# A change to a kernel

A Trainium2 kernel in raw Bass. Each change is traced through the code before it is run; then its result is given, and at the end why.

## The inputs

From the reference program:

~~~python
kernel_name = 'mk_adj_preln_d1_adj_r2_506873'
_drawn_inputs = setup_inputs
def setup_inputs(seed: int=0):
    np.random.seed(seed)
    _w = jnp.asarray
    def _rec_inputs():
        import jax
        import jax.numpy as jnp
        _gk = jax.random.key(seed)
        x = -0.000125 + 0.9999 * jax.random.normal(jax.random.fold_in(_gk, 1), (64, 128, 512), jnp.float32)
        _w = (1.0 + jnp.arange(128, dtype=jnp.float32)) ** (-0.5)
        _w = _w / _w.mean()
        _pij = jnp.clip(0.03125 * _w[:, None] * _w[None, :], 0.0, 1.0)
        _a = jax.random.uniform(jax.random.fold_in(_gk, 2), (128, 128)) < _pij
        adj = _a.astype(jnp.int32)
        return (x, adj)
    x, adj = _rec_inputs()
    def _L0_gnn_setup():
        import jax, jax.numpy as jnp
        import numpy as np
        B, N, E, H = (64, 256, 512, 16)
        DH = E // H
        key = jax.random.key(seed)
        ks = jax.random.split(key, 5)
        x = jax.random.normal(ks[0], (B, N, E), dtype=jnp.float32)
        Wqkv = jax.random.normal(ks[1], (E, 3 * E), dtype=jnp.float32) * 0.02
        bqkv = jnp.zeros((3 * E,), dtype=jnp.float32)
        Wproj = jax.random.normal(ks[2], (E, E), dtype=jnp.float32) * 0.02
        bproj = jnp.zeros((E,), dtype=jnp.float32)
        adj = jax.random.randint(ks[3], (N, N), 0, 2, dtype=jnp.int32)
        return {'x': x, 'Wqkv': Wqkv, 'bqkv': bqkv, 'Wproj': Wproj, 'bproj': bproj, 'adj': adj}
    _L0_gnn_all = _L0_gnn_setup()
    _L0_gnn_in = {k: v for k, v in _L0_gnn_all.items() if k in ('Wqkv', 'bqkv', 'Wproj', 'bproj')}
    del _L0_gnn_all
    return {'x': x, 'adj': adj, 'L0_gnn_Wqkv': _L0_gnn_in['Wqkv'], 'L0_gnn_bqkv': _L0_gnn_in['bqkv'], 'L0_gnn_Wproj': _L0_gnn_in['Wproj'], 'L0_gnn_bproj': _L0_gnn_in['bproj']}
def setup_inputs(seed=0):
    import zlib
    import numpy as np
    out = dict(_drawn_inputs(seed))
    spreads = {'L0_gnn_bqkv': (0.0, 0.1), 'L0_gnn_bproj': (0.0, 0.1)}
    factors = {}
    for name, (base, spread) in spreads.items():
        noise = np.random.default_rng([zlib.crc32(name.encode()), seed]).standard_normal(out[name].shape)
        drawn = base * np.exp(spread * noise) if base else spread * noise
        out[name] = jnp.asarray(drawn.astype(out[name].dtype))
    for name, factor in factors.items():
        out[name] = (out[name] * factor).astype(out[name].dtype)
    return out
~~~

## The kernel

This version passes the check below. Parts that the changes do not touch are left out, as marked.

~~~python
from contextlib import ExitStack
import concourse.bass as bass
from concourse import mybir
F32 = mybir.dt.float32
F32R = mybir.dt.float32r
I32 = mybir.dt.int32
ALU = mybir.AluOpType
ACT = mybir.ActivationFunctionType
AX_X = mybir.AxisListType.X
P = 128
HEADS = 16
EPS = 1e-5
MASKED = 2.0 ** 126
GROUP = 4
QUADRANT = 32
UNROLL = 2
def wait(engine, semaphore, value):
    if isinstance(value, int) and value <= 0:
        return
    engine.wait_ge(semaphore, value)
def graph_attention_block(nc, x, adj, w_qkv, b_qk_columns, b_v_columns, w_proj, b_proj, out):
    BATCHES, N, E = x.shape
    GROUPS = BATCHES // GROUP
    CHUNKS = E // P
    HPC = HEADS // CHUNKS
    DH = E // HEADS
    SCALE = float(DH) ** -0.5
    assert N == P and DH == QUADRANT and CHUNKS == GROUP and GROUPS % UNROLL == 0
    with ExitStack() as ctx:
        def sb(name, shape, dt=F32):
            return ctx.enter_context(nc.sbuf_tensor(name, shape, dt))
        def bank(name):
            return ctx.enter_context(nc.psum_tensor(name, [P, 512], F32))
        def sem(name):
            return ctx.enter_context(nc.semaphore(name))
# ... lines 36 to 39 left out
        bqk = sb("bqk", [P, 2 * CHUNKS])
# ... lines 41 to 45 left out
        x_in = sb("x_in", [P, 2, E])
# ... lines 47 to 52 left out
        q_pairs = sb("q_pairs", [P, 2, CHUNKS, 2, GROUP * N], F32R)
        kt = sb("kt", [P, 2, CHUNKS, GROUP * N])
        v = sb("v", [P, 2 * GROUP, E])
        kdiag_hi = sb("kdiag_hi", [P, CHUNKS, 2, 2, N], F32R)
        kdiag_lo = sb("kdiag_lo", [P, CHUNKS, 2, 2, N], F32R)
# ... lines 58 to 61 left out
        pt = sb("pt", [P, CHUNKS, HPC * N])
        yt_hi = sb("yt_hi", [P, CHUNKS, N], F32R)
        yt_lo = sb("yt_lo", [P, CHUNKS, N], F32R)
        residual = sb("residual", [P, 2, E])
        ps_scores = [bank("ps_scores0"), bank("ps_scores1")]
        ps_pt = [bank("ps_pt0"), bank("ps_pt1")]
        ps_qk = bank("ps_qk")
        ps_vo = bank("ps_vo")
        ps_ht = bank("ps_ht")
        ps_yt = bank("ps_yt")
        def q_bank(attention):
            return ps_qk if attention else ps_scores[0]
        def ht_bank(i, t):
            return (ps_ht, ps_yt, ps_vo, ps_pt[0])[t] if isinstance(i, int) and i == 0 else ps_ht
# ... lines 76 to 81 left out
        zeroed = sem("zeroed")
# ... lines 83 to 89 left out
        stats_ready = sem("stats_ready")
# ... lines 91 to 98 left out
        kt_ready = sem("kt_ready")
        q_in_psum = sem("q_in_psum")
        q_hi_ready = sem("q_hi_ready")
        q_ready = sem("q_ready")
        v_in_psum = sem("v_in_psum")
        v_ready = sem("v_ready")
        kdiag_hi_ready = sem("kdiag_hi_ready")
        kdiag_shifted_ready = sem("kdiag_shifted_ready")
        kdiag_ready = sem("kdiag_ready")
        scores_in_psum = sem("scores_in_psum")
        scores_masked = sem("scores_masked")
# ... lines 110 to 114 left out
        pt_ready = sem("pt_ready")
        pv_done = sem("pv_done")
        yt_hi_ready = sem("yt_hi_ready")
        yt_ready = sem("yt_ready")
        proj_in_psum = sem("proj_in_psum")
        res_biased = sem("res_biased")
        out_ready = sem("out_ready")
        def part(w, n):
            return w[:, :, n * E:(n + 1) * E]
# ... lines 124 to 129 left out
        W_K, W_Q, W_V, W_PROJ = range(4)
        pieces = [(W_K, slice(0, P)), (W_Q, slice(0, P)), (W_V, slice(0, E)),
                  (W_K, slice(P, E)), (W_Q, slice(P, E)), (W_PROJ, slice(0, E))]
        K_FIRST, Q_FIRST, V_ALL, K_REST, Q_REST, PROJ_ALL = range(6)
        adj_int = pt[:, 0, 0:P].bitcast(I32)
        def x_arrival(i, t):
            slot = t % 2
            if isinstance(i, int) and i == 0:
                return (x_in[:, slot, :], x_loaded[slot], 16) if t < 2 else (residual[:, slot, :], early_x_loaded[slot], 16)
            return x_in[:, slot, :], x_loaded[slot], 16 * (2 * i + t // 2)
        HALF = P // 2
        def half(jj):
            return slice(HALF * jj, HALF * (jj + 1))
        def spread(j, shifted):
            quadrant = (j + 2) % 4 if shifted else j
            return slice(QUADRANT * quadrant, QUADRANT * (quadrant + 1)), j // 2, j % 2
        def by_head(tile):
            return tile.rearrange("p (h n) -> p h n", h=HPC)
        def pipeline(engine, step, attention_step):
            first, last = 3, GROUPS - 1
            turns = (last - first + 1) // UNROLL
            for i in range(first):
                for t in range(GROUP):
                    step(i, t, i % 2, i < GROUPS, 1 <= i, 2 <= i, i == 2 and t == 0)
            with engine.Fori(first, first + turns * UNROLL, UNROLL) as base:
                for u in range(UNROLL):
                    for t in range(GROUP):
                        step(base + u, t, (first + u) % 2, True, True, True, False)
            for i in range(first + turns * UNROLL, GROUPS + 1):
                for t in range(GROUP):
                    step(i, t, i % 2, i < GROUPS, True, True, False)
            for t in range(GROUP):
                attention_step(GROUPS + 1, t, (GROUPS + 1) % 2)
        def has_next(i, t):
            return not isinstance(i, int) or 0 <= 4 * (i - 2) + t + 1 < BATCHES
        def group_steps(i, t):
            return 4 * (i - 1) if t < GROUP - 1 else 4 * i
        block = ctx.enter_context(nc.Block())
        @block.sync
        def _(sp):
            def load_x(i, t):
                f = 4 * i + t
                tile, loaded, _ = x_arrival(i, t)
                if not (isinstance(i, int) and i == 0):
                    sp.wait_ge(ht_in_psum, f - 1)
                sp.dma_start(tile, x[bass.ds(f, 1)].rearrange("b n e -> (b n) e")).then_inc(loaded, 16)
            def store(b, slot):
                sp.wait_ge(out_ready, b + 1)
                sp.dma_start(out[bass.ds(b, 1)].rearrange("b n e -> (b n) e"), residual[:, slot, :]).then_inc(stored[slot], 16)
            def load_weights(n):
                source = w_proj if n == W_PROJ else w_qkv[:, (E, 0, 2 * E)[n]:(2 * E, E, 3 * E)[n]]
                sp.dma_start(weights[n][0], source.rearrange("(k p) n -> p k n", p=P)).then_inc(w_loaded[n], 16)
# ... lines 182 to 185 left out
            sp.dma_start(adj_int, adj).then_inc(consts_loaded, 16)
            sp.dma_start(bqk[:, :], b_qk_columns).then_inc(consts_loaded, 16)
            sp.dma_start(bv[:, :], b_v_columns).then_inc(consts_loaded, 16)
            sp.dma_start(out_bias[:, :], b_proj.to_broadcast([P, E])).then_inc(consts_loaded, 16)
            load_weights(W_V)
            load_weights(W_PROJ)
            def step(i, t, par, front, middle, attention, opening):
                slot = t % 2
                if front and not (isinstance(i, int) and i == 0):
                    load_x(i, t)
                if attention:
                    a = 4 * (i - 2) + t
                    earlier = isinstance(i, int) and i == 2 and t < 2
                    if not earlier:
                        store(a - 2, slot)
                        sp.wait_ge(stored[slot], 16 * (2 * (i - 2) + t // 2))
                    sp.dma_start(residual[:, slot, :], x[bass.ds(a, 1)].rearrange("b n e -> (b n) e")).then_inc(res_loaded[slot], 16)
            pipeline(sp, step, lambda i, t, par: step(i, t, par, False, False, True, False))
            for b in (BATCHES - 2, BATCHES - 1):
                store(b, b % 2)
            for slot in range(2):
                sp.wait_ge(stored[slot], 16 * (BATCHES // 2))
        @block.gpsimd
        def _(pool):
            nc.gpsimd.memset(identity[:, :], 0.0).then_inc(zeroed, 1)
            nc.gpsimd.memset(minus_half[:, :], -0.5).then_inc(zeroed, 1)
            pool.wait_ge(zeroed, 2)
            nc.gpsimd.affine_select(out=identity[:, :], in_=identity[:, :], compare_op=ALU.not_equal, fill=1.0, base=0,
                                    pattern=[[-1, P]], channel_multiplier=1).then_inc(identity_ready, 1)
            nc.gpsimd.memset(kdiag_hi[:, :, :, :, :].bitcast(F32), 0.0).then_inc(zeroed, 1)
            nc.gpsimd.memset(kdiag_lo[:, :, :, :, :].bitcast(F32), 0.0).then_inc(zeroed, 1)
            def inverse_std(f, slot):
                pool.wait_ge(eps_added, f + 1)
                nc.gpsimd.tensor_tensor(rstd[:, slot, :], var_eps[:, slot, :], minus_half[:, :], ALU.pow).then_inc(rstd_ready, 1)
            def bias_residual(i, t):
                slot = t % 2
                pool.wait_ge(res_loaded[slot], 16 * (2 * (i - 2) + t // 2 + 1))
                pool.wait_ge(out_bias_ready, 1)
                nc.gpsimd.tensor_tensor(residual[:, slot, :], residual[:, slot, :], out_bias[:, :],
                                        ALU.add).then_inc(res_biased, 1)
            def normalise_probs(a, c):
                pool.wait_ge(inv_sum_ready, 4 * a + c + 1)
                heads = slice(HPC * c, HPC * (c + 1))
                nc.gpsimd.tensor_tensor(by_head(probs[:, c, :]), by_head(probs[:, c, :]),
                                        inv_sum[:, heads].unsqueeze(2).to_broadcast([P, HPC, N]),
                                        ALU.mult).then_inc(probs_ready, 1)
            def step(i, t, par, front, middle, attention, opening):
                a = 4 * (i - 2) + t
                if attention:
                    if not opening:
                        bias_residual(i, t)
                    normalise_probs(a, 0)
                if front:
                    inverse_std(4 * i + t, t % 2)
                if attention:
                    normalise_probs(a, 1)
                    normalise_probs(a, 2)
                    normalise_probs(a, 3)
                    if opening:
                        bias_residual(i, t)
            def attention_step(i, t, par):
                a = 4 * (i - 2) + t
                for c in range(CHUNKS):
                    normalise_probs(a, c)
                bias_residual(i, t)
            pipeline(pool, step, attention_step)
        @block.scalar
        def _(act):
            def split_high(piece):
                n, columns = pieces[piece]
                act.wait_ge(w_loaded[n], 16)
                stage, high, _ = weights[n]
                nc.scalar.activation(high[:, :, columns], stage[:, :, columns], ACT.Copy).then_inc(w_hi_ready, 1)
            def exp_chunk(a, c):
                act.wait_ge(neg_max_ready, 4 * a + c + 1)
                for h in range(HPC * c, HPC * (c + 1)):
                    tile = probs[:, c, N * (h % HPC):N * (h % HPC + 1)]
                    last = nc.scalar.activation(tile, tile, ACT.Exp, bias=neg_max[:, h:h + 1], scale=-1.0, accum_out=row_sum[:, h:h + 1])
                last.then_inc(exp_ready, 1)
            def keep_v(m, i, t, par):
                act.wait_ge(v_in_psum, m + 1)
                wait(act, pv_done, 16 * (i - 2))
                nc.scalar.activation(v[:, GROUP * (1 - par) + t, :], ps_vo[:, :], ACT.Copy).then_inc(v_ready, 1)
            def pt_chunk(a, c):
                act.wait_ge(pt_in_psum, 4 * a + c + 1)
                wait(act, pv_done, 4 * a)
                nc.scalar.activation(pt[:, c, :], ps_pt[c % 2][:, :], ACT.Copy).then_inc(pt_ready, 1)
            def spread_shifted(a, i, t, par, quadrants, first):
                npar, nt = (par if t < 3 else 1 - par, (t + 1) % GROUP)
                if first:
                    wait(act, scores_in_psum, 4 * (a + 1))
                    act.wait_ge(zeroed, 4)
                    act.wait_ge(kt_ready, group_steps(i, t))
                for j in quadrants:
                    rows, jj, block = spread(j, True)
                    nc.scalar.activation(kdiag_hi[rows, :, jj, block, :],
                                         kt[QUADRANT * j:QUADRANT * (j + 1), npar, :, N * nt:N * (nt + 1)],
                                         ACT.Copy).then_inc(kdiag_shifted_ready, 1)
            def yt_high(a):
                act.wait_ge(pv_done, 4 * (a + 1))
                wait(act, proj_in_psum, a)
                nc.scalar.activation(yt_hi[:, :, :], ps_yt[:, :].rearrange("p (c n) -> p c n", c=CHUNKS),
                                     ACT.Copy).then_inc(yt_hi_ready, 1)
            def step(i, t, par, front, middle, attention, opening):
                f, m, a = 4 * i + t, 4 * (i - 1) + t, 4 * (i - 2) + t
                if attention:
                    exp_chunk(a, 0)
                if middle:
                    if isinstance(i, int) and i == 1 and t == 0:
                        act.wait_ge(consts_loaded, 64)
                    act.wait_ge(k_in_psum, m + 1)
                    wait(act, kdiag_ready, 16 * (i - 2))
                    nc.scalar.activation(kt[:, 1 - par, t, :], ps_qk[:, :], ACT.Identity,
                                         bias=bqk[:, CHUNKS + t:CHUNKS + t + 1]).then_inc(kt_ready, 1)
                if attention:
                    exp_chunk(a, 1)
                    exp_chunk(a, 2)
                    exp_chunk(a, 3)
                    pt_chunk(a, 0)
                if has_next(i, t):
                    spread_shifted(a, i, t, par, (0, 1), True)
                if attention:
                    pt_chunk(a, 1)
                if has_next(i, t):
                    spread_shifted(a, i, t, par, (2, 3), False)
                if middle:
                    act.wait_ge(q_in_psum, m + 1)
                    wait(act, scores_in_psum, 16 * (i - 2))
                    for jj in range(2):
                        nc.scalar.activation(q_pairs[half(jj), 1 - par, t, jj, :], q_bank(attention)[half(jj), :], ACT.Identity,
                                             bias=bqk[half(jj), t:t + 1]).then_inc(q_hi_ready, 1)
                if attention:
                    pt_chunk(a, 2)
                    pt_chunk(a, 3)
                if front:
                    act.wait_ge(ht_in_psum, f + 1)
                    wait(act, v_in_psum, 4 * (i - 1))
                    nc.scalar.activation(ht_hi[:, par, :, N * t:N * (t + 1)], ht_bank(i, t)[:, :].rearrange("p (k n) -> p k n", k=CHUNKS),
                                         ACT.Relu).then_inc(ht_hi_ready, 1)
                if attention:
                    yt_high(a)
                if middle:
                    keep_v(m, i, t, par)
                if isinstance(i, int):
                    for piece in {(0, 1): (K_FIRST,), (0, 2): (Q_FIRST,), (0, 3): (V_ALL, K_REST, Q_REST),
                                  (1, 0): (PROJ_ALL,)}.get((i, t), ()):
                        split_high(piece)
            def attention_step(i, t, par):
                a = 4 * (i - 2) + t
                exp_chunk(a, 0)
                if t > 0:
                    yt_high(a - 1)
                exp_chunk(a, 1)
                exp_chunk(a, 2)
                exp_chunk(a, 3)
                if has_next(i, t):
                    spread_shifted(a, i, t, par, (0, 1), True)
                pt_chunk(a, 0)
                if has_next(i, t):
                    spread_shifted(a, i, t, par, (2, 3), False)
                pt_chunk(a, 1)
                pt_chunk(a, 2)
                pt_chunk(a, 3)
            pipeline(act, step, attention_step)
            yt_high(BATCHES - 1)
        @block.vector
        def _(dve):
            def row_stats(i, t):
                tile, loaded, count = x_arrival(i, t)
                dve.wait_ge(loaded, count)
                nc.vector.bn_stats(stats[:, :], tile).then_inc(stats_ready, 1)
            def moments(f, slot):
                nc.vector.bn_aggr(mean_var[:, slot, :], stats[:, :]).then_inc(moments_ready, 1)
                dve.wait_ge(moments_ready, f + 1)
                nc.vector.tensor_scalar(var_eps[:, slot, :], mean_var[:, slot, 1:2], EPS, None, ALU.add).then_inc(eps_added, 1)
            def normalise(i, t):
                f, slot = 4 * i + t, t % 2
                dve.wait_ge(rstd_ready, f + 1)
                rows = x_arrival(i, t)[0]
                nc.vector.tensor_scalar(rows, rows, mean_var[:, slot, 0:1], rstd[:, slot, :],
                                        ALU.subtract, ALU.mult).then_inc(normed_ready, 1)
            def split_low(piece):
                n, columns = pieces[piece]
                dve.wait_ge(w_hi_ready, piece + 1)
                stage, high, low = weights[n]
                nc.vector.tensor_tensor(low[:, :, columns], stage[:, :, columns], high[:, :, columns].bitcast(F32),
                                        ALU.subtract).then_inc(w_ready, 1)
            def low_ht(i, t, par):
                f = 4 * i + t
                dve.wait_ge(ht_hi_ready, f + 1)
                nc.vector.scalar_tensor_tensor(out=ht_lo[:, par, :, N * t:N * (t + 1)],
                                               in0=ht_bank(i, t)[:, :].rearrange("p (k n) -> p k n", k=CHUNKS), scalar=0.0,
                                               in1=ht_hi[:, par, :, N * t:N * (t + 1)].bitcast(F32),
                                               op0=ALU.max, op1=ALU.subtract).then_inc(ht_ready, 1)
            def widen_bv():
                dve.wait_ge(consts_loaded, 64)
                wide = bv[:, :].unsqueeze(2).to_broadcast([P, CHUNKS, P])
                nc.vector.tensor_copy(yt_hi[:, :, :], wide).then_inc(bv_wide_ready, 1)
                dve.wait_ge(bv_wide_ready, 1)
                nc.vector.tensor_tensor(yt_lo[:, :, :], wide, yt_hi[:, :, :].bitcast(F32), ALU.subtract).then_inc(bv_wide_ready, 1)
            def make_out_bias():
                dve.wait_ge(bv_projected, 1)
                nc.vector.tensor_tensor(out_bias[:, :], ps_yt[:, :], out_bias[:, :], ALU.add).then_inc(out_bias_ready, 1)
            def make_mask():
                dve.wait_ge(consts_loaded, 64)
                dve.wait_ge(identity_ready, 1)
                nc.vector.tensor_tensor(mask_bias[:, :], adj_int, identity[:, :], ALU.add).then_inc(mask_step, 1)
                dve.wait_ge(mask_step, 1)
                nc.vector.tensor_scalar(mask_bias[:, :], mask_bias[:, :], 0.0, None, ALU.is_gt).then_inc(mask_step, 1)
                dve.wait_ge(mask_step, 2)
                nc.vector.tensor_scalar(mask_bias[:, :], mask_bias[:, :], 1.0, -MASKED, ALU.subtract, ALU.mult).then_inc(mask_step, 1)
                dve.wait_ge(mask_step, 3)
            def masked_max(a, c):
                dve.wait_ge(scores_in_psum, 4 * a + c + 1)
                wait(dve, pt_in_psum, 4 * a + c - 3)
                nc.vector.scalar_tensor_tensor(out=by_head(probs[:, c, :]), in0=by_head(ps_scores[c % 2][:, :]), scalar=-SCALE,
                                               in1=mask_bias[:, :].unsqueeze(1).to_broadcast([P, HPC, N]),
                                               op0=ALU.mult, op1=ALU.add).then_inc(scores_masked, 1)
                heads = slice(HPC * c, HPC * (c + 1))
                dve.wait_ge(scores_masked, 4 * a + c + 1)
                nc.vector.tensor_reduce(neg_max[:, heads], by_head(probs[:, c, :]), AX_X, ALU.min).then_inc(neg_max_ready, 1)
            def invert_sum(a, c):
                heads = slice(HPC * c, HPC * (c + 1))
                dve.wait_ge(exp_ready, 4 * a + c + 1)
                nc.vector.reciprocal(inv_sum[:, heads], row_sum[:, heads]).then_inc(inv_sum_ready, 1)
            def add_residual(b, slot):
                dve.wait_ge(proj_in_psum, b + 1)
                dve.wait_ge(res_biased, b + 1)
                nc.vector.tensor_tensor(residual[:, slot, :], ps_vo[:, :], residual[:, slot, :], ALU.add).then_inc(out_ready, 1)
            def spread_high(a, i, t, par):
                npar, nt = (par if t < 3 else 1 - par, (t + 1) % GROUP)
                dve.wait_ge(kt_ready, group_steps(i, t))
                wait(dve, scores_in_psum, 4 * (a + 1))
                dve.wait_ge(zeroed, 4)
                for j in range(HPC):
                    rows, jj, block = spread(j, False)
                    nc.vector.tensor_copy(kdiag_hi[rows, :, jj, block, :],
                                          kt[rows, npar, :, N * nt:N * (nt + 1)]).then_inc(kdiag_hi_ready, 1)
            def spread_low(a, t, par):
                npar, nt = (par if t < 3 else 1 - par, (t + 1) % GROUP)
                for j in range(HPC):
                    rows, jj, block = spread(j, False)
                    dve.wait_ge(kdiag_hi_ready, 4 * (a + 1) + j + 1)
                    nc.vector.tensor_tensor(kdiag_lo[rows, :, jj, block, :], kt[rows, npar, :, N * nt:N * (nt + 1)],
                                            kdiag_hi[rows, :, jj, block, :].bitcast(F32),
                                            ALU.subtract).then_inc(kdiag_ready, 1)
            def yt_low(a):
                dve.wait_ge(yt_hi_ready, a + 1)
                nc.vector.tensor_tensor(yt_lo[:, :, :], ps_yt[:, :].rearrange("p (c n) -> p c n", c=CHUNKS),
                                        yt_hi[:, :, :].bitcast(F32), ALU.subtract).then_inc(yt_ready, 1)
            def first_front():
                def rows(t):
                    row_stats(0, t)
                    dve.wait_ge(stats_ready, t + 1)
                    moments(t, t % 2)
                rows(0)
                rows(1)
                normalise(0, 0)
                rows(2)
                normalise(0, 1)
                rows(3)
                normalise(0, 2)
                low_ht(0, 0, 0)
                normalise(0, 3)
                low_ht(0, 1, 0)
                split_low(K_FIRST)
                low_ht(0, 2, 0)
                split_low(Q_FIRST)
                low_ht(0, 3, 0)
                split_low(V_ALL)
                split_low(K_REST)
                split_low(Q_REST)
            def step(i, t, par, front, middle, attention, opening):
                f, m, a = 4 * i + t, 4 * (i - 1) + t, 4 * (i - 2) + t
                if not middle:
                    if t == 0:
                        first_front()
                    return
                if attention:
                    masked_max(a, 0)
                if front:
                    row_stats(i, t)
                if attention:
                    masked_max(a, 1)
                if front:
                    dve.wait_ge(stats_ready, f + 1)
                if attention:
                    invert_sum(a, 0)
                if front:
                    moments(f, t % 2)
                if attention:
                    masked_max(a, 2)
                    invert_sum(a, 1)
                    masked_max(a, 3)
                    invert_sum(a, 2)
                if has_next(i, t):
                    spread_high(a, i, t, par)
                if attention and not opening:
                    add_residual(a - 1, (t - 1) % 2)
                if attention:
                    invert_sum(a, 3)
                if has_next(i, t):
                    spread_low(a, t, par)
                if opening:
                    make_out_bias()
                if front:
                    normalise(i, t)
                for jj in range(2):
                    dve.wait_ge(q_hi_ready, 2 * m + jj + 1)
                    done = nc.vector.scalar_tensor_tensor(out=q_pairs[half(1 - jj), 1 - par, t, jj, :],
                                                          in0=q_bank(attention)[half(jj), :], scalar=bqk[half(jj), t:t + 1],
                                                          in1=q_pairs[half(jj), 1 - par, t, jj, :].bitcast(F32),
                                                          op0=ALU.add, op1=ALU.subtract)
                done.then_inc(q_ready, 1)
                if front:
                    low_ht(i, t, par)
                if isinstance(i, int) and (i, t) == (1, 0):
                    split_low(PROJ_ALL)
                if isinstance(i, int) and (i, t) == (1, 1):
                    widen_bv()
                    make_mask()
                if attention:
                    yt_low(a)
            def attention_step(i, t, par):
                a = 4 * (i - 2) + t
                masked_max(a, 0)
                masked_max(a, 1)
                invert_sum(a, 0)
                masked_max(a, 2)
                if t > 0:
                    yt_low(a - 1)
                invert_sum(a, 1)
                masked_max(a, 3)
                invert_sum(a, 2)
                if has_next(i, t):
                    spread_high(a, i, t, par)
                invert_sum(a, 3)
                if has_next(i, t):
                    spread_low(a, t, par)
                add_residual(a - 1, (t - 1) % 2)
# ... lines 526 to 529 left out
        def _(pe):
            pe.wait_ge(identity_ready, 1)
            def three_passes(out_tile, stationary, moving, ks, first, last):
                (s_hi, s_lo), (m_hi, m_lo) = stationary, moving
                for k in ks:
                    for n, (s, m) in enumerate(((s_hi, m_hi), (s_hi, m_lo), (s_lo, m_hi))):
                        done = nc.tensor.matmul(out_tile, s(k), m(k), start=(first and k == ks[0] and n == 0),
                                                stop=(last and k == ks[-1] and n == 2))
                return done
            def projection(out_tile, stationary, moving, half):
                ks = list(range(CHUNKS // 2)) if half == 0 else list(range(CHUNKS // 2, CHUNKS))
                return three_passes(out_tile, stationary, moving, ks, half == 0, half == 1)
            def parts(hi, lo, at):
                return (lambda k: at(hi, k)), (lambda k: at(lo, k))
            def qk_half(bank, i, t, par, offset, half):
                return projection(bank[:, :],
                                  parts(wqkv_hi, wqkv_lo, lambda w, k: w[:, k, offset + P * t:offset + P * (t + 1)]),
                                  parts(ht_hi, ht_lo, lambda h, k: h[:, 1 - par, k, :]), half)
            def k_half(i, t, par, half, attention, opening):
                m = 4 * (i - 1) + t
                if half == 0:
                    if isinstance(i, int) and i == 1 and t < 2:
                        pe.wait_ge(w_ready, (K_FIRST, K_REST)[t] + 1)
                    if t == 0:
                        pe.wait_ge(ht_ready, 4 * i)
                    if attention and not opening:
                        pe.wait_ge(q_ready, m)
                    else:
                        wait(pe, kt_ready, m)
                done = qk_half(ps_qk, i, t, par, E, half)
                if half == 1:
                    done.then_inc(k_in_psum, 1)
            def q_half(i, t, par, half, attention):
                m = 4 * (i - 1) + t
                if half == 0:
                    if isinstance(i, int) and i == 1 and t < 2:
                        pe.wait_ge(w_ready, (Q_FIRST, Q_REST)[t] + 1)
                    if attention:
                        pe.wait_ge(kt_ready, m + 1)
                    else:
                        wait(pe, q_ready, m)
                done = qk_half(q_bank(attention), i, t, par, 0, half)
                if half == 1:
                    done.then_inc(q_in_psum, 1)
            def v_half(i, t, par, half, after_projection):
                if isinstance(i, int) and i == 1 and t == 0 and half == 0:
                    pe.wait_ge(w_ready, V_ALL + 1)
                if half == 0 and after_projection:
                    pe.wait_ge(out_ready, 4 * (i - 2) + t)
                elif half == 0:
                    wait(pe, v_ready, 4 * (i - 1) + t)
                done = projection(ps_vo[:, :],
                                  parts(ht_hi, ht_lo, lambda h, k: h[:, 1 - par, k, N * t:N * (t + 1)]),
                                  parts(wqkv_hi, wqkv_lo, lambda w, k: w[:, k, 2 * E:3 * E]), half)
                if half == 1:
                    done.then_inc(v_in_psum, 1)
            def proj_half(b, vs, half):
                if half == 0:
                    pe.wait_ge(yt_ready, b + 1)
                    pe.wait_ge(v_ready, vs)
                done = projection(ps_vo[:, :], parts(yt_hi, yt_lo, lambda y, k: y[:, k, :]),
                                  parts(wproj_hi, wproj_lo, lambda w, k: w[:, k, :]), half)
                if half == 1:
                    done.then_inc(proj_in_psum, 1)
            def scores(i, t, par, c):
                a = 4 * (i - 2) + t
                if c == 0:
                    pe.wait_ge(kdiag_ready, 4 * (a + 1))
                    pe.wait_ge(kdiag_shifted_ready, 4 * (a + 1))
                    if t == 0:
                        pe.wait_ge(q_ready, 4 * (i - 1))
                wait(pe, scores_masked, 4 * a + c - 1)
                for jj in range(2):
                    q_tile = q_pairs[:, par, c, jj, N * t:N * (t + 1)]
                    pair = ps_scores[c % 2][:, 2 * N * jj:2 * N * (jj + 1)]
                    nc.tensor.matmul(pair, q_tile, kdiag_hi[:, c, jj, :, :], start=True, stop=False)
                    last = nc.tensor.matmul(pair, q_tile, kdiag_lo[:, c, jj, :, :], start=False, stop=True)
                last.then_inc(scores_in_psum, 1)
            def transpose_probs(a, c):
                pe.wait_ge(probs_ready, 4 * a + c + 1)
                wait(pe, pt_ready, 4 * a + c - 1)
                for j in range(HPC):
                    last = nc.tensor.transpose(ps_pt[c % 2][:, N * j:N * (j + 1)], probs[:, c, N * j:N * (j + 1)], identity[:, :])
                last.then_inc(pt_in_psum, 1)
            def pv(i, t, par, c):
                a = 4 * (i - 2) + t
                if c == 0:
                    if isinstance(a, int) and a == 0:
                        pe.wait_ge(out_bias_ready, 1)
                    pe.wait_ge(v_ready, a + 1)
                    wait(pe, yt_ready, a)
                pe.wait_ge(pt_ready, 4 * a + c + 1)
                for j in range(HPC):
                    h = HPC * c + j
                    last = nc.tensor.matmul(ps_yt[QUADRANT * j:QUADRANT * (j + 1), N * c:N * (c + 1)],
                                            v[:, GROUP * par + t, DH * h:DH * (h + 1)],
                                            pt[:, c, N * j:N * (j + 1)], start=True, stop=True)
                last.then_inc(pv_done, 1)
            def transpose_rows(i, t):
                f = 4 * i + t
                pe.wait_ge(normed_ready, f + 1)
                if not (isinstance(i, int) and i == 0):
                    pe.wait_ge(ht_ready, f)
                for k in range(CHUNKS):
                    last = nc.tensor.transpose(ht_bank(i, t)[:, N * k:N * (k + 1)], x_arrival(i, t)[0][:, P * k:P * (k + 1)], identity[:, :])
                last.then_inc(ht_in_psum, 1)
            def project_bv():
                pe.wait_ge(w_ready, PROJ_ALL + 1)
                pe.wait_ge(bv_wide_ready, 2)
                last = three_passes(ps_yt[:, :], parts(yt_hi, yt_lo, lambda y, k: y[:, k, :]),
                                    parts(wproj_hi, wproj_lo, lambda w, k: w[:, k, :]), list(range(CHUNKS)), True, True)
                last.then_inc(bv_projected, 1)
            def step(i, t, par, front, middle, attention, opening):
                a, v_steps = 4 * (i - 2) + t, 4 * (i - 1) + t
                if not attention:
                    if middle:
                        k_half(i, t, par, 0, attention, opening)
                        k_half(i, t, par, 1, attention, opening)
                        q_half(i, t, par, 0, attention)
                        q_half(i, t, par, 1, attention)
                        v_half(i, t, par, 0, False)
                        v_half(i, t, par, 1, False)
                    transpose_rows(i, t)
                    return
                scores(i, t, par, 0)
                k_half(i, t, par, 0, attention, opening)
                scores(i, t, par, 1)
                k_half(i, t, par, 1, attention, opening)
                scores(i, t, par, 2)
                if not opening:
                    proj_half(a - 1, v_steps, 0)
                scores(i, t, par, 3)
                if not opening:
                    proj_half(a - 1, v_steps, 1)
                else:
                    project_bv()
                q_half(i, t, par, 0, attention)
                transpose_probs(a, 0)
                q_half(i, t, par, 1, attention)
                transpose_probs(a, 1)
                v_half(i, t, par, 0, not opening)
                transpose_probs(a, 2)
                transpose_probs(a, 3)
                v_half(i, t, par, 1, not opening)
                if front:
                    transpose_rows(i, t)
                pv(i, t, par, 0)
                pv(i, t, par, 1)
                pv(i, t, par, 2)
                pv(i, t, par, 3)
            def attention_step(i, t, par):
                a = 4 * (i - 2) + t
                scores(i, t, par, 0)
                if t > 0:
                    pv(i, t - 1, par, 1)
                    transpose_probs(a - 1, 3)
                scores(i, t, par, 1)
                if t > 0:
                    pv(i, t - 1, par, 2)
                    pv(i, t - 1, par, 3)
                scores(i, t, par, 2)
                scores(i, t, par, 3)
                transpose_probs(a, 0)
                proj_half(a - 1, BATCHES, 0)
                transpose_probs(a, 1)
                proj_half(a - 1, BATCHES, 1)
                transpose_probs(a, 2)
                pv(i, t, par, 0)
                if t == GROUP - 1:
                    pv(i, t, par, 1)
                    transpose_probs(a, 3)
                    pv(i, t, par, 2)
                    pv(i, t, par, 3)
            pipeline(pe, step, attention_step)
            proj_half(BATCHES - 1, BATCHES, 0)
            proj_half(BATCHES - 1, BATCHES, 1)
def kernel(x, adj, L0_gnn_Wqkv, L0_gnn_bqkv, L0_gnn_Wproj, L0_gnn_bproj):
    import numpy as np
    import concourse.bacc as bacc
    from concourse.bass_utils import run_bass_kernel_spmd
    e = L0_gnn_Wproj.shape[0]
    bqkv = np.asarray(L0_gnn_bqkv)
    arrays = {
        "x": np.ascontiguousarray(x),
        "adj": np.ascontiguousarray(adj),
        "w_qkv": np.ascontiguousarray(L0_gnn_Wqkv),
        "b_qk_columns": np.ascontiguousarray(bqkv[:2 * e].reshape(2 * e // P, P).T),
        "b_v_columns": np.ascontiguousarray(bqkv[2 * e:].reshape(e // P, P).T),
# ... lines 718 to 721 left out
    args = [nc.dram_tensor(f"in_{name}", a.shape, mybir.dt.from_np(a.dtype), kind="ExternalInput").ap()
            for name, a in arrays.items()]
    out = nc.dram_tensor("out_0", arrays["x"].shape, F32, kind="ExternalOutput").ap()
# ... lines 725 to 728 left out
~~~

## The check

Each version is built for the chip and then run in the instruction-level simulator with its race detector on. The run must end, and the outputs must be finite and agree with the reference within bounds. A version can fail by a data race, a semaphore race, a deadlock, NaN or inf, wrong values, a read of memory that it has not written, or a refusal by the build. The simulator fills memory that was never written with NaN and refuses most reads of bytes that still belong to an earlier tile.

## Change 1, to the kernel above

~~~diff
--- before.py
+++ after.py
@@ -161,7 +161,11 @@
             for t in range(GROUP):
                 attention_step(GROUPS + 1, t, (GROUPS + 1) % 2)
         def has_next(i, t):
-            return not isinstance(i, int) or 0 <= 4 * (i - 2) + t + 1 < BATCHES
+            return not isinstance(i, int) or 0 <= 4 * (i - 2) + t + 1 < BATCHES - GROUP
+        def is_last_middle(i):
+            return isinstance(i, int) and i == GROUPS
+        def q_whole(c):
+            return x_in[:, c, :] if c < 2 else kt[:, GROUPS % 2, c, :]
         def group_steps(i, t):
             return 4 * (i - 1) if t < GROUP - 1 else 4 * i
         block = ctx.enter_context(nc.Block())
@@ -311,7 +315,12 @@
                 if middle:
                     act.wait_ge(q_in_psum, m + 1)
                     wait(act, scores_in_psum, 16 * (i - 2))
-                    for jj in range(2):
+                    if is_last_middle(i):
+                        if t == 2:
+                            act.wait_ge(kdiag_ready, 4 * (BATCHES - GROUP))
+                        nc.scalar.activation(q_whole(t), q_bank(attention)[:, :], ACT.Identity,
+                                             bias=bqk[:, t:t + 1]).then_inc(q_hi_ready, 2)
+                    for jj in range(2 if not is_last_middle(i) else 0):
                         nc.scalar.activation(q_pairs[half(jj), 1 - par, t, jj, :], q_bank(attention)[half(jj), :], ACT.Identity,
                                              bias=bqk[half(jj), t:t + 1]).then_inc(q_hi_ready, 1)
                 if attention:
@@ -337,12 +346,8 @@
                     yt_high(a - 1)
                 exp_chunk(a, 1)
                 exp_chunk(a, 2)
+                pt_chunk(a, 0)
                 exp_chunk(a, 3)
-                if has_next(i, t):
-                    spread_shifted(a, i, t, par, (0, 1), True)
-                pt_chunk(a, 0)
-                if has_next(i, t):
-                    spread_shifted(a, i, t, par, (2, 3), False)
                 pt_chunk(a, 1)
                 pt_chunk(a, 2)
                 pt_chunk(a, 3)
@@ -490,13 +495,129 @@
                     make_out_bias()
                 if front:
                     normalise(i, t)
-                for jj in range(2):
+                for jj in range(2 if not is_last_middle(i) else 0):
                     dve.wait_ge(q_hi_ready, 2 * m + jj + 1)
                     done = nc.vector.scalar_tensor_tensor(out=q_pairs[half(1 - jj), 1 - par, t, jj, :],
                                                           in0=q_bank(attention)[half(jj), :], scalar=bqk[half(jj), t:t + 1],
                                                           in1=q_pairs[half(jj), 1 - par, t, jj, :].bitcast(F32),
                                                           op0=ALU.add, op1=ALU.subtract)
-                done.then_inc(q_ready, 1)
+                if not is_last_middle(i):
+                    done.then_inc(q_ready, 1)
+                if front:
+                    low_ht(i, t, par)
+                if isinstance(i, int) and (i, t) == (1, 0):
+                    split_low(PROJ_ALL)
+                if isinstance(i, int) and (i, t) == (1, 1):
+                    widen_bv()
+                    make_mask()
+                if attention:
+                    yt_low(a)
+            def attention_step(i, t, par):
+                a = 4 * (i - 2) + t
+                if t == 0:
+                    masked_max(a, 0)
+                masked_max(a, 1)
+                invert_sum(a, 0)
+                masked_max(a, 2)
+                if t > 0:
+                    yt_low(a - 1)
+                invert_sum(a, 1)
+                masked_max(a, 3)
+                invert_sum(a, 2)
+                add_residual(a - 1, (t - 1) % 2)
+                if t < GROUP - 1:
+                    masked_max(a + 1, 0)
+                invert_sum(a, 3)
+            def add_residual(b, slot):
+                dve.wait_ge(proj_in_psum, b + 1)
+                dve.wait_ge(res_biased, b + 1)
+                nc.vector.tensor_tensor(residual[:, slot, :], ps_vo[:, :], residual[:, slot, :], ALU.add).then_inc(out_ready, 1)
+            def spread_high(a, i, t, par):
+                npar, nt = (par if t < 3 else 1 - par, (t + 1) % GROUP)
+                dve.wait_ge(kt_ready, group_steps(i, t))
+                wait(dve, scores_in_psum, 4 * (a + 1))
+                dve.wait_ge(zeroed, 4)
+                for j in range(HPC):
+                    rows, jj, block = spread(j, False)
+                    nc.vector.tensor_copy(kdiag_hi[rows, :, jj, block, :],
+                                          kt[rows, npar, :, N * nt:N * (nt + 1)]).then_inc(kdiag_hi_ready, 1)
+            def spread_low(a, t, par):
+                npar, nt = (par if t < 3 else 1 - par, (t + 1) % GROUP)
+                for j in range(HPC):
+                    rows, jj, block = spread(j, False)
+                    dve.wait_ge(kdiag_hi_ready, 4 * (a + 1) + j + 1)
+                    nc.vector.tensor_tensor(kdiag_lo[rows, :, jj, block, :], kt[rows, npar, :, N * nt:N * (nt + 1)],
+                                            kdiag_hi[rows, :, jj, block, :].bitcast(F32),
+                                            ALU.subtract).then_inc(kdiag_ready, 1)
+            def yt_low(a):
+                dve.wait_ge(yt_hi_ready, a + 1)
+                nc.vector.tensor_tensor(yt_lo[:, :, :], ps_yt[:, :].rearrange("p (c n) -> p c n", c=CHUNKS),
+                                        yt_hi[:, :, :].bitcast(F32), ALU.subtract).then_inc(yt_ready, 1)
+            def first_front():
+                def rows(t):
+                    row_stats(0, t)
+                    dve.wait_ge(stats_ready, t + 1)
+                    moments(t, t % 2)
+                rows(0)
+                rows(1)
+                normalise(0, 0)
+                rows(2)
+                normalise(0, 1)
+                rows(3)
+                normalise(0, 2)
+                low_ht(0, 0, 0)
+                normalise(0, 3)
+                low_ht(0, 1, 0)
+                split_low(K_FIRST)
+                low_ht(0, 2, 0)
+                split_low(Q_FIRST)
+                low_ht(0, 3, 0)
+                split_low(V_ALL)
+                split_low(K_REST)
+                split_low(Q_REST)
+            def step(i, t, par, front, middle, attention, opening):
+                f, m, a = 4 * i + t, 4 * (i - 1) + t, 4 * (i - 2) + t
+                if not middle:
+                    if t == 0:
+                        first_front()
+                    return
+                if attention:
+                    masked_max(a, 0)
+                if front:
+                    row_stats(i, t)
+                if attention:
+                    masked_max(a, 1)
+                if front:
+                    dve.wait_ge(stats_ready, f + 1)
+                if attention:
+                    invert_sum(a, 0)
+                if front:
+                    moments(f, t % 2)
+                if attention:
+                    masked_max(a, 2)
+                    invert_sum(a, 1)
+                    masked_max(a, 3)
+                    invert_sum(a, 2)
+                if has_next(i, t):
+                    spread_high(a, i, t, par)
+                if attention and not opening:
+                    add_residual(a - 1, (t - 1) % 2)
+                if attention:
+                    invert_sum(a, 3)
+                if has_next(i, t):
+                    spread_low(a, t, par)
+                if opening:
+                    make_out_bias()
+                if front:
+                    normalise(i, t)
+                for jj in range(2 if not is_last_middle(i) else 0):
+                    dve.wait_ge(q_hi_ready, 2 * m + jj + 1)
+                    done = nc.vector.scalar_tensor_tensor(out=q_pairs[half(1 - jj), 1 - par, t, jj, :],
+                                                          in0=q_bank(attention)[half(jj), :], scalar=bqk[half(jj), t:t + 1],
+                                                          in1=q_pairs[half(jj), 1 - par, t, jj, :].bitcast(F32),
+                                                          op0=ALU.add, op1=ALU.subtract)
+                if not is_last_middle(i):
+                    done.then_inc(q_ready, 1)
                 if front:
                     low_ht(i, t, par)
                 if isinstance(i, int) and (i, t) == (1, 0):
@@ -552,7 +673,9 @@
                         pe.wait_ge(w_ready, (K_FIRST, K_REST)[t] + 1)
                     if t == 0:
                         pe.wait_ge(ht_ready, 4 * i)
-                    if attention and not opening:
+                    if is_last_middle(i) and t > 0:
+                        pe.wait_ge(q_hi_ready, 2 * m)
+                    elif attention and not opening:
                         pe.wait_ge(q_ready, m)
                     else:
                         wait(pe, kt_ready, m)
@@ -604,6 +727,15 @@
                     pair = ps_scores[c % 2][:, 2 * N * jj:2 * N * (jj + 1)]
                     nc.tensor.matmul(pair, q_tile, kdiag_hi[:, c, jj, :, :], start=True, stop=False)
                     last = nc.tensor.matmul(pair, q_tile, kdiag_lo[:, c, jj, :, :], start=False, stop=True)
+                last.then_inc(scores_in_psum, 1)
+            def whole_scores(i, t, par, c):
+                a = 4 * (i - 2) + t
+                pe.wait_ge(q_hi_ready, 2 * BATCHES)
+                pe.wait_ge(scores_masked, 4 * a + c - 1)
+                for j in range(HPC):
+                    rows = slice(QUADRANT * j, QUADRANT * (j + 1))
+                    last = nc.tensor.matmul(ps_scores[c % 2][:, N * j:N * (j + 1)], q_whole(c)[rows, N * t:N * (t + 1)],
+                                            kt[rows, par, c, N * t:N * (t + 1)], start=True, stop=True)
                 last.then_inc(scores_in_psum, 1)
             def transpose_probs(a, c):
                 pe.wait_ge(probs_ready, 4 * a + c + 1)
@@ -679,27 +811,22 @@
                 pv(i, t, par, 3)
             def attention_step(i, t, par):
                 a = 4 * (i - 2) + t
-                scores(i, t, par, 0)
-                if t > 0:
-                    pv(i, t - 1, par, 1)
-                    transpose_probs(a - 1, 3)
-                scores(i, t, par, 1)
-                if t > 0:
-                    pv(i, t - 1, par, 2)
-                    pv(i, t - 1, par, 3)
-                scores(i, t, par, 2)
-                scores(i, t, par, 3)
+                if t == 0:
+                    whole_scores(i, t, par, 0)
+                    whole_scores(i, t, par, 1)
+                whole_scores(i, t, par, 2)
+                whole_scores(i, t, par, 3)
+                proj_half(a - 1, BATCHES, 0)
                 transpose_probs(a, 0)
-                proj_half(a - 1, BATCHES, 0)
+                proj_half(a - 1, BATCHES, 1)
                 transpose_probs(a, 1)
-                proj_half(a - 1, BATCHES, 1)
+                if t < GROUP - 1:
+                    whole_scores(i, t + 1, par, 0)
+                    whole_scores(i, t + 1, par, 1)
                 transpose_probs(a, 2)
-                pv(i, t, par, 0)
-                if t == GROUP - 1:
-                    pv(i, t, par, 1)
-                    transpose_probs(a, 3)
-                    pv(i, t, par, 2)
-                    pv(i, t, par, 3)
+                transpose_probs(a, 3)
+                for c in range(CHUNKS):
+                    pv(i, t, par, c)
             pipeline(pe, step, attention_step)
             proj_half(BATCHES - 1, BATCHES, 0)
             proj_half(BATCHES - 1, BATCHES, 1)
~~~

### Trace

1. The diff in order.
   - `has_next` now stops at `BATCHES - GROUP` = 60. `is_last_middle` (i = 16) and `q_whole` (x_in slots 0 and 1, kt[:, 0, 2..3]) are new.
   - ACT step at i = 16: one evacuation of Q to `q_whole(t)`, q_hi_ready +2, and a kdiag_ready wait at t = 2.
   - ACT `attention_step`: spreads removed, `pt_chunk(a, 0)` moved before `exp_chunk(a, 3)`.
   - DVE: no q-low work at i = 16. A new `attention_step` is followed by second copies of the helpers and of `step`.
   - PE `k_half`: waits q_hi_ready at i = 16, t > 0.
   - PE `whole_scores` is new: K = 32 fp32 matmuls into ps_scores.
   - PE `attention_step` is reordered.

2. Sizes: BATCHES 64, GROUPS 16, CHUNKS 4, HPC 4. `pipeline` runs i = 0..2 static, 3..14 in Fori, 15 and 16 static, then 17 as attention only. `GROUPS % 2` is 0. At i = 16 par is 0, at i = 17 par is 1.

3. has_next. For i = 16: t = 0, 1, 2 give 57, 58, 59 (true) and t = 3 gives 60 (false). Spreads cover batches 0..59, so kdiag_ready ends at 240. The new wait asks 4 * 60 = 240. The last consumer, `scores(16, 3)`, asks 4 * 60. Both counts agree.

4. Who still uses kt[:, 0, 2..3] when ACT overwrites it? Batches 57..59 are spread from parity 0 at i = 16, t = 0..2. DVE's last read is `spread_low(58)`, which brings kdiag_ready to 240, and ACT waits for that before the t = 2 write. ACT's own `spread_shifted` (2, 3) is earlier on its strict FIFO queue. DVE reaches `spread_low` before anything needing Q of this step, so the wait makes no cycle. Closed.

5. Who still uses x_in? The last loads are f = 62 and 63; PE transposes them at i = 15. ACT waited `ht_in_psum` = 64 at (15, 3) before any i = 16 work. The transposes waited normed_ready, which follows the DMA and the statistics. SP loads only when `front`. Closed.

6. Q's bank at i = 16: `q_bank(True)` is ps_qk. K at t = 0 waits q_ready 60; DVE made exactly 60. At t = 1, m = 61, the wait is q_hi_ready 122 = 2 * 60 + 2. At t = 3 it is 126. The total is 128, which `whole_scores` awaits. Q over K in the bank waits kt_ready m + 1. DVE no longer reads ps_qk there, so the ACT increment suffices. The overview in the Trainium skill gives compute semaphores an increment of 1; a +2 on one activation is unusual, and whether the builder objects is not settled by the lines. All increments come from one engine, and every wait is on an even total at that stage, so no semaphore ambiguity arises.

7. Which DVE `attention_step` is in force? The hunk inserts new text before the tail of the old `step`; its trailing context stops at the `(1, 0)` test. The old `attention_step` therefore remains below and rebinds the name before `pipeline` is called (lines 526 to 529 are left out, the call presumably among them). So the running order is the old: max0, max1, inv0, max2, yt_low(a-1), inv1, max3, inv2, inv3, add_residual(a-1). Its has_next is false for 61..64. The duplicate helpers and `step` match the first ones. Each mask is still done once per chunk.

8. Does the old DVE order deadlock with the new PE order? For a = 61, PE issued scores (61, 0) and (61, 1) between transposes of 60. These wait scores_masked 4*60 + 3 = 243 and 244, reached by max(60, 2) and max(60, 3). Those need scores (60, 2..3), already issued, and exp (60, 1), which ACT reaches after yt_high(59). No transpose 2 or 3 is needed. Closed.

9. The rest of the turn. PE proj(a-1) needs yt_low(a-1), which follows max2; scores 2 and 3 are issued before proj. ACT's pt0 needs transpose 0, which needs inv0 and Pool; exp3 follows. inv3 then feeds transpose 3, whose other wait is pt_ready 4a + 2, met by pt1. pv waits yt_ready a, already given. DVE add_residual(a-1) needs proj, issued by then, and res_biased a, made in Pool's previous turn. For a = 60 yt_low(59) came in step (16, 3). PE's final proj(63) needs yt_high(63), which ACT issues after the pipeline, and yt_low(63), which would have to be in the omitted DVE lines.

10. Overwrites. max(a+1, 0) waits pt_in_psum 4a + 1, so probs chunk 0 has been transposed. ps_scores bank 0 for (a+1, 0) waits for max(a, 2), bank 1 for max(a, 3). pt is rewritten after pv_done 4a. ps_vo: yt_ready for a-1 implies add_residual(a-2) went before on DVE. yt_hi waits proj_in_psum a-1. All closed.

11. Values in `whole_scores`. kt[rows, 1, c, N*t..] is K of group 15: ACT wrote `1 - par` = 1 at i = 16, and `q_half(16, 3)` had waited kt_ready 64. q_whole(c) holds 128 features by 4 batches, bias added. Head j lands at column N*j, as in the pair layout (2N*jj + N*block). Both operands are F32 and start at partitions 0, 32, 64, 96, legal row tiles. Every matmul has start=True on its own columns, with no accumulation left open, so clearing bits loses nothing.

12. Do the four row tiles collide in PSUM? The output bank is the same for j = 0..3, all 128 partitions, disjoint columns. The Trainium skill's PSUM page measured PSUM_COLLISION (status 1004) for two TensorE writes from different row tiles into one bank and quadrant. No wait separates the four. That is a real hazard on silicon. Under the check, the four are on one engine, write disjoint bytes, and matmuls start and complete in program order per the TensorE page. Whether the simulator's detector models row-tile conflicts is not shown; this remains the open risk.

13. Weighing. No certain fault was found: counts close, reused buffers are released, and the shadowed DVE function still works. The first possible fault is the row-tile bank conflict (B), then a refusal of the +2 increment (H). The riskiest new access that closes is the kt[:, 0, 2] overwrite, held by `act.wait_ge(kdiag_ready, 4 * (BATCHES - GROUP))`. A pass is the more likely result.

Verdict before the run: it passes the check (chance of passing: 73 in 100).

### Result

The version failed with a data race.

~~~text
RaceCondition: Single-core race (core 0)
WRITE(kt) without proper synchronization with prior op READ(kt) which is Activation instruction #1789, but this WRITE is only synchronized with Activation instructions through #1787.
Prior Instruction I-2024 : ACT Activation wait:S[kt_ready]>=60 out=[dt.float32r@kdiag_hi_set+131072:[[2048, 32], [512, 4], [1, 128]]] in=[dt.float32@kt_set+384:[[4096, 32], [512, 4], [1, 128]], 0, 1, 0] func=ActivationFunctionType.Copy  update:S[kdiag_shifted_ready]++1
Current Instruction I-2034 : ACT Activation out=[dt.float32@kt_set+1024:[[4096, 128], [1, 512]]] in=[dt.float32@ps_qk_set:[[512, 128], [1, 512]], dt.float32@bqk_set+2:[[8, 128], [1, 1]], 1, 0] func=ActivationFunctionType.Identity  update:S[q_hi_ready]+=2
~~~

## Trying a fix

The prior instruction reads kt at +384 (parity 0, nt 3) and writes kdiag_hi from partition 64: j = 0 of `spread_shifted(58, ...)` at i = 16, t = 2. The current one writes kt at +1024, chunk 2 of parity 0, with the t = 2 line that uses `q_whole(t)`. Both run on ACT, and the write is synchronised only through #1787, short of read #1789. Change 1's `q_whole` set this off. Its kdiag_ready wait covers DVE's reads only; step 4 of the trace relied on queue order for ACT's own. The repair must wait for ACT's completed copies: batches 0 to 59 give 4 increments each, so kdiag_shifted_ready 240. Placed at t = 2, it also covers the write of chunk 3. x_in has no ACT reader, so it needs no such wait.

~~~diff
--- before.py
+++ after.py
@@ -319,4 +319,5 @@
                         if t == 2:
                             act.wait_ge(kdiag_ready, 4 * (BATCHES - GROUP))
+                            act.wait_ge(kdiag_shifted_ready, 4 * (BATCHES - GROUP))
                         nc.scalar.activation(q_whole(t), q_bank(attention)[:, :], ACT.Identity,
                                              bias=bqk[:, t:t + 1]).then_inc(q_hi_ready, 2)
~~~

The count 240 is reached by the fourth copy of batch 59, which ACT issues earlier in the same step, so the wait can end and covers every ACT read of kt parity 0. No later increment exists to disturb it. It adds no buffer and no wait on another engine. What remains is what the race may have hidden: the four row tiles of `whole_scores` writing one bank, and the reordered last turns, whose counts close. A pass is likelier. Chance of passing: 77 in 100.

The patched version failed with a data race.

~~~text
PsumBankConflict: PSUM bank conflict (core 0): PE WRITE(ps_scores0) and the earlier PE WRITE(ps_scores0) both use PSUM bank 0, partitions 0-31, and nothing orders them: the earlier instruction is PE instruction #6161 and engine PE is only synchronized with PE instructions through #6138. PSUM collision: two Tensor Engine matmuls from different row tiles (stationary operands at SBUF partitions 0 and 32, tiling mode 32x128) write the same PSUM bank quadrant (partitions 0-127 and 0-127) without ordering. The PE array runs different row tiles of one tiling mode concurrently; on trn2 this is NRT error 1004 (PSUM_COLLISION) at 4 or more fp32 columns per matmul and silently wrong sums at 1-2 columns. Order the two with a semaphore wait, or put them on different banks. (neuron-cc's scheduler fences such pairs, in a pass concourse does not run; Tile serializes the accesses to each PSUM bank.)
[cut]
~~~

### A second try, on top of the first

The first fault is gone: the new message names ps_scores0, not kt, so another fault that the race hid now shows. It is the hazard of step 12. `whole_scores` issues four matmuls per chunk whose operands start at partitions 0, 32, 64 and 96, all into `ps_scores[c % 2]`. The message names the first two; PE is synchronised only through #6138, short of #6161. Its end is cut. Only the last matmul increments anything, so nothing orders the four, and disjoint columns do not help on all 128 partitions. Each must complete before the next starts. A semaphore of their own does this: three increments per chunk, chunks issued in order 4 * t + c. Separate banks would change the layout that `masked_max` reads. Reuse of a bank across chunks is already ordered through scores_masked.

~~~diff
--- before.py
+++ after.py
@@ -120,4 +120,5 @@
         res_biased = sem("res_biased")
         out_ready = sem("out_ready")
+        row_tile_done = sem("row_tile_done")
         def part(w, n):
             return w[:, :, n * E:(n + 1) * E]
@@ -738,4 +739,7 @@
                     last = nc.tensor.matmul(ps_scores[c % 2][:, N * j:N * (j + 1)], q_whole(c)[rows, N * t:N * (t + 1)],
                                             kt[rows, par, c, N * t:N * (t + 1)], start=True, stop=True)
+                    if j < HPC - 1:
+                        last.then_inc(row_tile_done, 1)
+                        pe.wait_ge(row_tile_done, (HPC - 1) * (CHUNKS * t + c) + j + 1)
                 last.then_inc(scores_in_psum, 1)
             def transpose_probs(a, c):
~~~

Every wait asks exactly what PE has already been told to increment: 1 to 3 for the first chunk, up to 48 for the last, so none can block. The fourth matmul keeps its scores_in_psum increment, and the next use of that bank waits for scores_masked behind it. The cost is one more semaphore, whose total in the left-out lines is not shown. A later fault in the reordered turns is possible, though their counts close. A pass is likely. Chance of passing: 84 in 100.

The patched version passed the check.

The pass bears out both orderings: `kdiag_shifted_ready` 240 before the `kt` overwrite, and `row_tile_done` between the row tiles of a chunk. The patched version was not run on a chip. The patch cures both faults and keeps the whole of change 1 apart from one thing: the four matmuls of a chunk can no longer overlap in the array. The run also bears out the reordered last turns under the check. The first try said that the `kdiag_ready` wait covers DVE's reads only. It also covers ACT's reads up to batch 58, because `spread_high` waits for `scores_in_psum` 236, which PE gives after it has waited for `kdiag_shifted_ready` 236; only the four reads of batch 59 were open.

## Why change 1 failed

The first message gives the deciding rule: an earlier read on the same compute engine still needs a wait that covers it, or an explicit drain, before the overwrite. In the passing kernel, parity 0 of `kt` was next overwritten only after a `k_in_psum` whose PE queue had already waited for all shifted spreads of that group.

For this pair harm on a chip is not shown: the Trainium skill calls ScalarE strict FIFO, and what it measures as stale is a same-engine read-after-write, not this write-after-read.

The second rule is in the Trainium skill's PSUM page and in the second message: TensorE writes from different row tiles of one tiling mode into one bank and quadrant need ordering between them, such as a wait, whatever their columns. That page measured error 1004 for this on trn2. The kernel's own `scores` used operands over all 128 partitions, so it had no row tiles to order.

The trace in hindsight. Step 4 went wrong. It found the right bytes and closed ACT's reads with "earlier on its strict FIFO queue". That took issue order for completion. The waits that bear on the overwrite are `q_in_psum`, `scores_in_psum` 224 and `kdiag_ready` 240. None follows the four reads of batch 59, because DVE's `spread_low` waits `kdiag_hi_ready`, not the shifted count. Step 13 repeated the closure by naming `kdiag_ready` as the line that holds the access.

Step 12 named the second fault exactly, and the second run reported it once the race was gone. Its facts hold; what failed was the weight. In-order completion does not keep row tiles apart in a bank, and an unknown detector was counted towards a pass. A hazard measured on silicon with no wait against it is a fault to mend before the run. The patched version mends it with a wait before each later row tile of a chunk.

To carry over. When a change reuses a buffer for a new write, list its last readers on every engine, the writer's own included, and match each with a semaphore count that the writer has waited for, directly or through another engine.
